# Attention-weighted keys: high and low key halves taken in one wide matmul, with the context's low half rebuilt from two PSUM column ranges

A Trainium2 kernel in raw Bass, reviewed for correctness before it was run.

## The reference

~~~python
import numpy as np
import jax
import jax.numpy as jnp
def _softmax(x, axis=-1):
    return jax.nn.softmax(x, axis=axis)
def _gelu(x):
    return jax.nn.gelu(x, approximate=True)
def _silu(x):
    return jax.nn.silu(x)
def _sigmoid(x):
    return jax.nn.sigmoid(x)
def _layernorm(x, axis=-1, eps=1e-05):
    m = jnp.mean(x, axis=axis, keepdims=True)
    v = jnp.var(x, axis=axis, keepdims=True)
    return (x - m) / jnp.sqrt(v + eps)
def _scatter_add(tgt, idx, src, axis=0):
    return tgt.at[idx].add(src)
def _segment_sum(src, seg, n):
    return jax.ops.segment_sum(src, seg, n)
kernel_name = 'mk_perceiver_d1_seqx_r4_8da7d9'
def setup_inputs(seed: int=0):
    np.random.seed(seed)
    _w = jnp.asarray
    def _rec_inputs():
        import jax
        import jax.numpy as jnp
        _rk = jax.random.key(seed)
        x = -0.0002928 + 1 * jax.random.normal(jax.random.fold_in(_rk, 1), (2, 256, 512), jnp.float32)
        _lenS = 256 - jax.random.randint(jax.random.fold_in(_rk, 7), (2,), 0, max(1, 256 // 4) + 1, jnp.int32)
        _lenS2 = 4096 - jax.random.randint(jax.random.fold_in(_rk, 8), (2,), 0, max(1, 4096 // 4) + 1, jnp.int32)
        _ctx_512P = jax.random.normal(jax.random.fold_in(_rk, 11), (2, 16, 128), jnp.float32)
        _ctx_512c = jax.random.dirichlet(jax.random.fold_in(_rk, 511), 0.3 * jnp.ones((16,), jnp.float32), (2, 4096))
        _ctx_512t = jnp.einsum('bsk,bkd->bsd', _ctx_512c, _ctx_512P)
        _ctx_512t = _ctx_512t * jax.lax.rsqrt(jnp.mean(jnp.square(_ctx_512t)) + 1e-12) * 0.953939
        ctx_512 = 0.000227908 + 0.99994 * (_ctx_512t + 0.3 * jax.random.normal(jax.random.fold_in(_rk, 611), (2, 4096, 128), jnp.float32))
        return (x, ctx_512)
    x, ctx_512 = _rec_inputs()
    def _L0_xattn_setup():
        import jax, jax.numpy as jnp
        import numpy as np
        B, S, L = (2, 256, 256)
        DIM_Q, H, K, D_C, D_CQ, R = (512, 16, 128, 128, 384, 64)
        def _rope_tables(length, dim):
            inv = 1.0 / 10000.0 ** (jnp.arange(0, dim, 2, dtype=jnp.float32) / dim)
            f = jnp.arange(length, dtype=jnp.float32)[:, None] * inv[None, :]
            sin = jnp.repeat(jnp.sin(f), 2, axis=-1)
            cos = jnp.repeat(jnp.cos(f), 2, axis=-1)
            return (sin, cos)
        def _rotate_half(x):
            half = x.shape[-1] // 2
            return jnp.concatenate([-x[..., half:], x[..., :half]], axis=-1)
        def _apply_rope(x, sin, cos):
            return x * cos + _rotate_half(x) * sin
        key = jax.random.key(seed)
        ks = jax.random.split(key, 8)
        return {'hidden_q': jax.random.normal(ks[0], (B, S, DIM_Q), jnp.float32), 'kv_c': jax.random.normal(ks[1], (B, L, D_C), jnp.float32), 'Wq': jax.random.normal(ks[2], (H * K, DIM_Q), jnp.float32) / np.sqrt(DIM_Q).astype(np.float32), 'w_kc_q': jax.random.normal(ks[3], (H, K, D_CQ), jnp.float32) / np.sqrt(K).astype(np.float32), 'w_kc_kv': jax.random.normal(ks[4], (H, K, D_C), jnp.float32) / np.sqrt(K).astype(np.float32), 'W_qr': jax.random.normal(ks[5], (H, D_CQ, R), jnp.float32) / np.float32(np.sqrt(D_CQ) * np.sqrt(R)), 'W_kr': jax.random.normal(ks[6], (H, D_C, R), jnp.float32) / np.sqrt(D_C).astype(np.float32), 'Wo': jax.random.normal(ks[7], (DIM_Q, H * K), jnp.float32) / np.sqrt(H * K).astype(np.float32)}
    _L0_xattn_all = _L0_xattn_setup()
    _L0_xattn_in = {k: v for k, v in _L0_xattn_all.items() if k in ('Wq', 'w_kc_q', 'w_kc_kv', 'W_qr', 'W_kr', 'Wo')}
    del _L0_xattn_all
    def _L0_attn_setup():
        import jax, jax.numpy as jnp
        import numpy as np
        B, N, D = (4, 1024, 512)
        H = 16
        KH = 16
        DK = D // H
        key = jax.random.key(seed)
        kx, kq, kk, kv, ko = jax.random.split(key, 5)
        s = 1.0 / np.sqrt(D).astype(np.float32)
        return {'x': jax.random.normal(kx, (B, N, D), jnp.float32), 'Wq': jax.random.normal(kq, (D, D), jnp.float32) * s, 'Wk': jax.random.normal(kk, (D, D), jnp.float32) * s, 'Wv': jax.random.normal(kv, (D, D), jnp.float32) * s, 'Wo': jax.random.normal(ko, (D, D), jnp.float32) * s}
    _L0_attn_all = _L0_attn_setup()
    _L0_attn_in = {k: v for k, v in _L0_attn_all.items() if k in ('Wq', 'Wk', 'Wv', 'Wo')}
    del _L0_attn_all
    def _L0_ffn_setup():
        import jax, jax.numpy as jnp
        import numpy as np
        DIM = 512
        HID = 1408
        ZERO_POINT = 128.0
        def _qlinear(x, wq, scale):
            W = (wq.astype(jnp.float32) - ZERO_POINT) * scale[:, None]
            return jnp.einsum('bsd,hd->bsh', x, W)
        key = jax.random.key(seed)
        ks = jax.random.split(key, 7)
        B, S = (4, 512)
        sg = jax.random.uniform(ks[1], (HID,)) * (0.02 / np.sqrt(DIM)) + 0.0001
        su = jax.random.uniform(ks[3], (HID,)) * (0.02 / np.sqrt(DIM)) + 0.0001
        sd = jax.random.uniform(ks[5], (DIM,)) * (0.02 / np.sqrt(HID)) + 0.0001
        return {'x': jax.random.normal(ks[0], (B, S, DIM), dtype=jnp.float32), 'wq_gate': jax.random.randint(ks[2], (HID, DIM), 0, 64, dtype=jnp.int32), 's_gate': sg, 'wq_up': jax.random.randint(ks[4], (HID, DIM), 0, 64, dtype=jnp.int32), 's_up': su, 'wq_down': jax.random.randint(ks[6], (DIM, HID), 0, 64, dtype=jnp.int32), 's_down': sd}
    _L0_ffn_all = _L0_ffn_setup()
    _L0_ffn_in = {k: v for k, v in _L0_ffn_all.items() if k in ('wq_gate', 's_gate', 'wq_up', 's_up', 'wq_down', 's_down')}
    del _L0_ffn_all
    return {'x': x, 'ctx_512': ctx_512, 'L0_xattn_Wq': _L0_xattn_in['Wq'], 'L0_xattn_w_kc_q': _L0_xattn_in['w_kc_q'], 'L0_xattn_w_kc_kv': _L0_xattn_in['w_kc_kv'], 'L0_xattn_W_qr': _L0_xattn_in['W_qr'], 'L0_xattn_W_kr': _L0_xattn_in['W_kr'], 'L0_xattn_Wo': _L0_xattn_in['Wo'], 'L0_attn_Wq': _L0_attn_in['Wq'], 'L0_attn_Wk': _L0_attn_in['Wk'], 'L0_attn_Wv': _L0_attn_in['Wv'], 'L0_attn_Wo': _L0_attn_in['Wo'], 'L0_ffn_wq_gate': _L0_ffn_in['wq_gate'], 'L0_ffn_s_gate': _L0_ffn_in['s_gate'], 'L0_ffn_wq_up': _L0_ffn_in['wq_up'], 'L0_ffn_s_up': _L0_ffn_in['s_up'], 'L0_ffn_wq_down': _L0_ffn_in['wq_down'], 'L0_ffn_s_down': _L0_ffn_in['s_down']}
def reference(x, ctx_512, L0_xattn_Wq, L0_xattn_w_kc_q, L0_xattn_w_kc_kv, L0_xattn_W_qr, L0_xattn_W_kr, L0_xattn_Wo, L0_attn_Wq, L0_attn_Wk, L0_attn_Wv, L0_attn_Wo, L0_ffn_wq_gate, L0_ffn_s_gate, L0_ffn_wq_up, L0_ffn_s_up, L0_ffn_wq_down, L0_ffn_s_down):
    import jax
    import jax.numpy as jnp
    def _L0_xattn_ref(hidden_q, kv_c, Wq, w_kc_q, w_kc_kv, W_qr, W_kr, Wo):
        import jax, jax.numpy as jnp
        import numpy as np
        B, S, L = (2, 256, 256)
        DIM_Q, H, K, D_C, D_CQ, R = (512, 16, 128, 128, 384, 64)
        def _rope_tables(length, dim):
            inv = 1.0 / 10000.0 ** (jnp.arange(0, dim, 2, dtype=jnp.float32) / dim)
            f = jnp.arange(length, dtype=jnp.float32)[:, None] * inv[None, :]
            sin = jnp.repeat(jnp.sin(f), 2, axis=-1)
            cos = jnp.repeat(jnp.cos(f), 2, axis=-1)
            return (sin, cos)
        def _rotate_half(x):
            half = x.shape[-1] // 2
            return jnp.concatenate([-x[..., half:], x[..., :half]], axis=-1)
        def _apply_rope(x, sin, cos):
            return x * cos + _rotate_half(x) * sin
        Bv, Sv, _ = hidden_q.shape
        _, Lv, _ = kv_c.shape
        q_hk = (hidden_q @ Wq.T).reshape(Bv, Sv, H, K)
        q_big = jnp.einsum('bshk,hkq->bshq', q_hk, w_kc_q)
        sin_q, cos_q = _rope_tables(Sv, D_CQ)
        q_big = _apply_rope(q_big, sin_q[None, :, None, :], cos_q[None, :, None, :])
        sin_k, cos_k = _rope_tables(Lv, D_C)
        kv_r = _apply_rope(kv_c, sin_k[None], cos_k[None])
        q_r = jnp.einsum('bshq,hqr->bhsr', q_big, W_qr)
        k_r = jnp.einsum('bld,hdr->bhlr', kv_r, W_kr)
        scores = jnp.einsum('bhsr,bhlr->bhsl', q_r, k_r)
        attn = jax.nn.softmax(scores, axis=-1)
        ctx_c = jnp.einsum('bhsl,bld->bhsd', attn, kv_r)
        ctx_lat = jnp.einsum('bhsd,hkd->bhsk', ctx_c, w_kc_kv)
        ctx = ctx_lat.transpose(0, 2, 1, 3).reshape(Bv, Sv, H * K)
        return ctx @ Wo.T
    def _L0_attn_ref(x, Wq, Wk, Wv, Wo):
        import jax, jax.numpy as jnp
        import numpy as np
        B, N, D = (4, 1024, 512)
        H = 16
        KH = 16
        DK = D // H
        b, n, d = x.shape
        q = (x @ Wq).reshape(b, n, H, DK)
        k = (x @ Wk).reshape(b, n, KH, DK)
        v = (x @ Wv).reshape(b, n, KH, DK)
        scores = jnp.einsum('bnhd,bnkd->bnhk', q, k)
        o = jnp.einsum('bnhk,bnkd->bnhd', scores, v)
        return o.reshape(b, n, d) @ Wo
    def _L0_ffn_ref(x, wq_gate, s_gate, wq_up, s_up, wq_down, s_down):
        import jax, jax.numpy as jnp
        import numpy as np
        DIM = 512
        HID = 1408
        ZERO_POINT = 128.0
        def _qlinear(x, wq, scale):
            W = (wq.astype(jnp.float32) - ZERO_POINT) * scale[:, None]
            return jnp.einsum('bsd,hd->bsh', x, W)
        gate = _qlinear(x, wq_gate, s_gate)
        gate = jax.nn.silu(gate)
        up = _qlinear(x, wq_up, s_up)
        return _qlinear(gate * up, wq_down, s_down)
    x = x + _L0_xattn_ref(_layernorm(x, axis=-1), ctx_512, L0_xattn_Wq, L0_xattn_w_kc_q, L0_xattn_w_kc_kv, L0_xattn_W_qr, L0_xattn_W_kr, L0_xattn_Wo)
    x = x + _L0_attn_ref(_layernorm(x, axis=-1), L0_attn_Wq, L0_attn_Wk, L0_attn_Wv, L0_attn_Wo)
    x = x + _L0_ffn_ref(_layernorm(x, axis=-1), L0_ffn_wq_gate, L0_ffn_s_gate, L0_ffn_wq_up, L0_ffn_s_up, L0_ffn_wq_down, L0_ffn_s_down)
    return x
_drawn_inputs = setup_inputs
def setup_inputs(seed=0):
    import zlib
    import numpy as np
    out = dict(_drawn_inputs(seed))
    spreads = {}
    factors = {'L0_ffn_s_gate': 8.0, 'L0_ffn_s_up': 8.0, 'L0_ffn_s_down': 8.0}
    for name, (base, spread) in spreads.items():
        noise = np.random.default_rng([zlib.crc32(name.encode()), seed]).standard_normal(out[name].shape)
        drawn = base * np.exp(spread * noise) if base else spread * noise
        out[name] = jnp.asarray(drawn.astype(out[name].dtype))
    for name, factor in factors.items():
        out[name] = (out[name] * factor).astype(out[name].dtype)
    return out
~~~

## The kernel before

This version passed the check below.

Parts that the change does not touch are left out, as marked.

~~~python
from contextlib import ExitStack
import numpy as np
import concourse.bass as bass
from concourse import mybir
F32 = mybir.dt.float32
F32R = mybir.dt.float32r
F16 = mybir.dt.float16
BF16 = mybir.dt.bfloat16
I32 = mybir.dt.int32
ALU = mybir.AluOpType
ACT = mybir.ActivationFunctionType
AX_X = mybir.AxisListType.X
P = 128
B, S, D = 2, 256, 512
NT = B * S // P
DC = D // P
H = 16
L = 4096
DCQ, R = 384, 64
QC = DCQ // P
CHUNK = 1024
NCH = L // CHUNK
HALF = 512
LB = L // P
TPH = S // P
NSTEP = NCH * TPH
PIECE = 512
NP = L // PIECE
HID = 1408
HC = HID // P
DK = D // H
NG = P // 8
EPS = 1e-5
ZERO_POINT = 128.0
PSCALE = 2.0 ** 14
EXP_BITS = 0x7F800000
EXP_ONE = 1 << 23
AHEAD = 9
FIRST = 5
KEPT = 6
DRAIN = 8
SPLIT_FROM, SPLIT_EVERY = 7, 8
EARLY_SIZES = 4
SPLITS = NP + H
RING = 3
TURNED = 4
SOON = 12
WO_COL = 1 + 2 * H
ROPE_TURNS = (1, 0, 2)
ROPE_STEPS = 9
NQT = B * H * TPH
def build(nc, x, ctx_kv, wq_t, w_kcq, w_qr, w_kr, w_kckv, wo_t, cos_q, sin_q, cos_k, sin_k,
          w_mix, w_gu, w_dn, s_gu, s_dn, out):
    with ExitStack() as stack:
        def sem(name):
            return stack.enter_context(nc.semaphore(name))
        def sb(st, name, shape, dt=F32):
            return st.enter_context(nc.sbuf_tensor(name, shape, dt))
        ps_s = stack.enter_context(nc.psum_tensor("ps_s", [P, 4, HALF], F32))
        ps_t = stack.enter_context(nc.psum_tensor("ps_t", [P, 2, HALF], F32))
        ps_o = stack.enter_context(nc.psum_tensor("ps_o", [P, 2, HALF], F32))
# ... lines 62 to 87 left out
        with ExitStack() as keys:
# ... lines 89 to 94 left out
            bound = sb(keys, "bound", [P, WO_COL + 1])
            power = sb(keys, "power", [P, 4, WO_COL + 1], I32)
            kscale = power[:, 2, 0:1].bitcast(F32)
            kunscale = power[:, 3, 0:1].bitcast(F32)
            wscale = power[:, 2, WO_COL:WO_COL + 1].bitcast(F32)
            wunscale = power[:, 3, WO_COL:WO_COL + 1].bitcast(F32)
            unscale = sb(keys, "unscale", [P, H])
            against = sb(keys, "against", [P, H])
            with ExitStack() as once:
                x_in1 = sb(once, "x_in1", [P, NT, D])
            with ExitStack() as st:
                xnT_hi = sb(st, "xnT_hi", [P, DC, B * S], F32R)
                xnT_lo = sb(st, "xnT_lo", [P, DC, B * S], F32R)
            kt1 = sb(keys, "kt1", [P, NP, 2, PIECE], F16)
            with ExitStack() as st:
                cs_k = sb(st, "cs_k", [P, 2, 2, PIECE])
                krot = sb(st, "krot", [P, B, PIECE])
                with ExitStack() as once:
                    wq_s = sb(once, "wq_s", [P, 2, DC, P])
                wq_lo = sb(st, "wq_lo", [P, 2, DC, P], F32R)
                wq_hi = sb(st, "wq_hi", [P, 2, DC, P], F32R)
                wkcq_s = sb(st, "wkcq_s", [P, 2, DCQ])
                wkckv_s = sb(st, "wkckv_s", [P, 2, P])
                wot_s = sb(st, "wot_s", [P, 2, D])
                cosq = sb(st, "cosq", [P, QC, S])
                sinq = sb(st, "sinq", [P, QC, S])
                qhk = sb(st, "qhk", [P, 2, B * S])
                qrot = sb(st, "qrot", [P, 2, QC, B * S])
                wqr_s = sb(st, "wqr_s", [P, 2, 2, QC, R])
                wkr_s = sb(st, "wkr_s", [P, 2, P])
                qr_s = sb(st, "qr_s", [P, B * S])
                q_size = sb(st, "q_size", [P, B * S], BF16)
                qcos = sb(st, "qcos", [P, 3, QC, B * S])
                xn = qcos[:, :, :, :].rearrange("p i c s -> p (i c s)")[:, 0:NT * D]\
                    .rearrange("p (t d) -> p t d", d=D)
            with ExitStack() as st:
                nmax = sb(st, "nmax", [P, 2, NCH])
                nrow = sb(st, "nrow", [P, 2, 1])
                rsum = sb(st, "rsum", [P, 2, NCH])
                pair_sum = sb(st, "pair_sum", [P, 2])
                lsum = sb(st, "lsum", [P, 2, 1])
                lrec = sb(st, "lrec", [P, 2, 1])
                q_raw = sb(st, "q_raw", [P, P])
                q_hi = sb(st, "q_hi", [P, 3, P], F16)
                q_lo = sb(st, "q_lo", [P, 3, P], F16)
                whole = sb(st, "whole", [P, 40])
                prob = sb(st, "prob", [P, 2, CHUNK])
                sized = sb(st, "sized", [P, KEPT, CHUNK])
                p_both = sb(st, "p_both", [P, RING, 2, CHUNK], F16)
                c_both = sb(st, "c_both", [P, 2, TPH, 2, P], F16)
                pt_both = sb(st, "pt_both", [P, TURNED, 2, CHUNK // P, P], F16)
                a_size = sb(st, "a_size", [P, B * S], BF16)
        xres = sb(stack, "xres", [P, NT, D])
        late = sb(stack, "late", [P, H, P])
        with ExitStack() as st:
            wdn_raw = sb(st, "wdn_raw", [P, HC, D], I32)
        with ExitStack() as st:
            wdn = sb(st, "wdn", [P, HC, D], F32R)
            yn = sb(st, "yn", [P, 2, D])
            nT_hi = sb(st, "nT_hi", [P, DC, TPH, P], F32R)
            nT_lo = sb(st, "nT_lo", [P, DC, TPH, P], F32R)
            wmix_hi = sb(st, "wmix_hi", [P, 3 * DC * D], F32R)
            qT = sb(st, "qT", [P, NG, P])
            kT = sb(st, "kT", [P, NG, P])
            vT = sb(st, "vT", [P, NG, P])
            vtok = sb(st, "vtok", [P, TPH, NG, DK])
            same = sb(st, "same", [P, TPH, 4, P])
            gact = late[:, 0:4, :].rearrange("p (i a) s -> p i (a s)", i=2)
            hid = late[:, 4:8, :].rearrange("p (i a) s -> p i (a s)", i=2)
            dsc = late[:, 8:12, :].rearrange("p a s -> p (a s)")
            sdn = late[:, 12:16, :].rearrange("p a s -> p (a s)")
            sgu = sb(st, "sgu", [P, HC, 2])
            mixT = sb(st, "mixT", [P, 2 * DC, P])
        kt = (kt0, kt1)
        wmix = kvr[:, :, :].rearrange("p b c -> p (b c)")
        hT_hi, hT_lo = hT[:, 0, :], hT[:, 1, :]
        x_in = [sem(f"x_in{i}") for i in range(2)]
        x_again = [sem(f"x_again{t}") for t in range(NT)]
        tab_in = sem("tab_in")
        cs_in = [sem(f"cs_in{i}") for i in range(2)]
        wq_in = [sem(f"wq_in{i}") for i in range(2)]
        wkcq_in = [sem(f"wkcq_in{i}") for i in range(2)]
        wrest_in = [sem(f"wrest_in{i}") for i in range(2)]
        wqr_in = [sem(f"wqr_in{i}") for i in range(2)]
        const_ok = sem("const_ok")
        st_ln = sem("st_ln")
        var_ok = sem("var_ok")
        rstd_ok = sem("rstd_ok")
        nmr_ok = sem("nmr_ok")
# ... lines 184 to 186 left out
        xnT_ok = sem("xnT_ok")
        wqh_ok = sem("wqh_ok")
        wq_ok = sem("wq_ok")
        a_done = sem("a_done")
        b_done = sem("b_done")
        r_done = sem("r_done")
        d_done = sem("d_done")
        c_done = sem("c_done")
        qhk_ok = sem("qhk_ok")
        qr_ok = sem("qr_ok")
        d_ok = sem("d_ok")
        qabs_ok = sem("qabs_ok")
        rope = sem("rope")
        kmax_ok = sem("kmax_ok")
        qsum_ok = sem("qsum_ok")
        wsum_ok = sem("wsum_ok")
        bound_mm = sem("bound_mm")
        bound_ok = sem("bound_ok")
        power_ok = sem("power_ok")
        krope = sem("krope")
        kt_in = [sem(f"kt_in{c}") for c in range(NCH)]
        kt_next = sem("kt_next")
        knh_done = sem("knh_done")
        kn_done = sem("kn_done")
        s_done = sem("s_done")
        m_done = sem("m_done")
        exp_done = sem("exp_done")
        pt_in = [sem(f"pt_in{i}") for i in range(TURNED)]
        hi_done = sem("hi_done")
        lo_done = sem("lo_done")
        pv_done = sem("pv_done")
        nrow_done = sem("nrow_done")
        pair_ok = sem("pair_ok")
        lsum_ok = sem("lsum_ok")
        lrec_ok = sem("lrec_ok")
        ctx_half = sem("ctx_half")
        ctx_done = sem("ctx_done")
        ctx_in = [sem(f"ctx_in{i}") for i in range(2)]
        split_raw = sem("split_raw")
        split_half = sem("split_half")
        wo_done = sem("wo_done")
        qh_done = sem("qh_done")
        q_scaled = sem("q_scaled")
        q_ready = sem("q_ready")
        wmix_in = [sem(f"wmix_in{m}") for m in range(4)]
        wdn_in = sem("wdn_in")
        wgu_in = [sem(f"wgu_in{j}") for j in range(HC)]
        full = sem("full")
        out_full = sem("out_full")
        out_free = sem("out_free")
        wmixh_ok = sem("wmixh_ok")
        wmixl_ok = sem("wmixl_ok")
        vh_ok = sem("vh_ok")
        act_free = sem("act_free")
        dve_free = sem("dve_free")
        res_ok = sem("res_ok")
        part_ok = sem("part_ok")
        yn_ok = sem("yn_ok")
        period_ok = sem("period_ok")
        mask_mm = sem("mask_mm")
        mask_ok = sem("mask_ok")
        wdn_ok = sem("wdn_ok")
        wgu_ok = sem("wgu_ok")
        gact_ok = sem("gact_ok")
        nh_ok = sem("nh_ok")
        hid_ok = sem("hid_ok")
        hh_ok = sem("hh_ok")
        h_ok = sem("h_ok")
        dsc_ok = sem("dsc_ok")
        y_ok = sem("y_ok")
        y_out = sem("y_out")
        block = stack.enter_context(nc.Block())
        x_v = x.rearrange("b (u p) d -> p (b u) d", p=P)
# ... lines 260 to 268 left out
        def split_place(k):
            if k < NP:
                return kvr[:, 1, k * PIECE:(k + 1) * PIECE], kn[:, 1, k, 0, :], kn[:, 1, k, 1, :], kscale
            h = k - NP
            return wo_abs[:, h * D:(h + 1) * D], wo16[:, h, 0, :], wo16[:, h, 1, :], wscale
# ... lines 274 to 293 left out
        KN_DONE = B * NP
        NCHUNK = NQT * NCH
        T0 = 4 * H
        @block.sync
        def _(sp):
# ... lines 299 to 355 left out
            def turn_keys(b, p, done):
                sp.wait_ge(kn_done, b * NP + p + 1)
                sp.dma_start(kt[b][:, p].rearrange("d a (c l) -> d (a c) l", l=P),
                             kn[:, b, p].rearrange("l a k -> l (a k)"), transpose=True).then_inc(done, 16)
            for p in range(NP):
                turn_keys(0, p, kt_in[p // 2])
            def turn_contexts(p):
                sp.wait_ge(ctx_done, 2 * (p + 1))
                sp.dma_start(ctx16[:, 2 * p:2 * p + 2].rearrange("d t a q -> d (t a) q"),
                             c_both[:, p % 2].rearrange("q t a d -> q (t a d)"), transpose=True)\
# ... lines 366 to 397 left out
        def _(pool):
# ... lines 399 to 410 left out
            def inverse_root(t0, n, done):
                pool.wait_ge(var_ok, done)
                nc.gpsimd.tensor_tensor(rstd[:, t0:t0 + n], mv[:, t0:t0 + n, 1], mhalf[:, 0:n],
                                        ALU.pow).then_inc(rstd_ok, 1)
            def norm_root(norm):
                k, t = NORMS.index(norm), norm[1]
                inverse_root(t, 1, 2 + k)
                pool.wait_ge(rstd_ok, 2 + k)
                nc.gpsimd.tensor_scalar(nmr[:, t:t + 1], mv[:, t, 0:1], rstd[:, t:t + 1], -1.0,
                                        ALU.mult, ALU.mult).then_inc(nmr_ok, 1)
            inverse_root(0, NT, 1)
            def kv_rope(p, i, k):
# ... lines 423 to 427 left out
                for a in range(2):
                    nc.gpsimd.tensor_tensor(rot[:, :, :, a, :], halves[:, :, :, 1 - a, :],
                                            sn[:, :, a, :].unsqueeze(1).to_broadcast([P, B, PIECE // P, P // 2]),
                                            ALU.mult).then_inc(krope, 1)
                pool.drain()
                nc.gpsimd.tensor_tensor(kv, kv, cs_k[:, i, 0, :].unsqueeze(1).to_broadcast([P, B, PIECE]),
                                        ALU.mult).then_inc(krope, 1)
                pool.drain()
                nc.gpsimd.tensor_tensor(kv, kv, krot[:, :, :], ALU.add).then_inc(krope, 1)
                pool.drain()
            with pool.Fori(0, NP // 2) as pair:
                kv_rope(2 * pair, 0, pair + 1)
                kv_rope(2 * pair + 1, 1, pair + 1)
            def split_keys(p):
                cols = slice(p * PIECE, (p + 1) * PIECE)
                nc.gpsimd.tensor_tensor(kn_raw[:, :], kvr[:, 0, cols], kscale.to_broadcast([P, PIECE]),
                                        ALU.mult).then_inc(knh_done, 1)
                pool.drain()
                nc.gpsimd.tensor_copy(kn[:, 0, p, 0, :], kn_raw[:, :]).then_inc(knh_done, 1)
                pool.drain()
                nc.gpsimd.tensor_tensor(kn[:, 0, p, 1, :], kn_raw[:, :], kn[:, 0, p, 0, :],
                                        ALU.subtract).then_inc(kn_done, 1)
                pool.drain()
            def split_query(t):
                i, h = t % 3, t // TPH % H
                nc.gpsimd.tensor_tensor(q_raw[:, :], qctx[:, t * P:(t + 1) * P],
                                        power[:, 2, 1 + h:2 + h].bitcast(F32).to_broadcast([P, P]),
                                        ALU.mult).then_inc(q_scaled, 1)
                pool.drain()
                if t >= 3:
                    pool.wait_ge(s_done, NCH * (t - 2))
                nc.gpsimd.tensor_copy(q_hi[:, i, :], q_raw[:, :]).then_inc(qh_done, 1)
                pool.drain()
                nc.gpsimd.tensor_tensor(q_lo[:, i, :], q_raw[:, :], q_hi[:, i, :], ALU.subtract).then_inc(q_ready, 1)
                pool.drain()
            def row_sum(t):
                i = t % 2
                pool.wait_ge(exp_done, NCH * (t + 1))
                nc.gpsimd.tensor_tensor(pair_sum[:, :], rsum[:, i, 0:2], rsum[:, i, 2:4], ALU.add).then_inc(pair_ok, 1)
                pool.wait_ge(pair_ok, t + 1)
                nc.gpsimd.tensor_scalar(lsum[:, i, :], pair_sum[:, 0:1], pair_sum[:, 1:2], PSCALE, ALU.add,
                                        ALU.mult).then_inc(lsum_ok, 1)
                pool.wait_ge(lsum_ok, t + 1)
                if t >= 2:
                    pool.wait_ge(ctx_done, t - 1)
                nc.gpsimd.tensor_tensor(lrec[:, i, :], lsum[:, i, :], minus[:, :], ALU.pow).then_inc(lrec_ok, 1)
            pool.wait_ge(power_ok, 4)
            pool.wait_ge(mask_mm, 1)
# ... lines 476 to 492 left out
        def _(act):
            act.dma_start(x_in1[:, 2:4, :], x_v[:, 2:4, :]).then_inc(x_in[1], 16)
            act.wait_ge(mask_mm, 1)
            nc.scalar.copy(mask[:, :], ps_o[:, 0, 0:P]).then_inc(mask_ok, 1)
            def round_wq(i, k):
                act.wait_ge(wq_in[i], 16 * k)
# ... lines 499 to 502 left out
            def take_d(h):
                act.wait_ge(d_done, h + 1)
                nc.scalar.copy(wo_abs[:, h * D:(h + 1) * D], ps_o[:, 1, :]).then_inc(d_ok, 1)
            def take_qr(p):
                act.wait_ge(r_done, p + 1)
                nc.scalar.copy(qr_s[:, :], ps_o[:, 0, :] if p == H // 2 - 1 else ps_t[:, 1, :]).then_inc(qr_ok, 1)
            def take_qabs(p):
                act.wait_ge(c_done, 2 * p + 2)
# ... lines 511 to 596 left out
            def take_context(t):
# ... lines 598 to 602 left out
                nc.scalar.mul(c_both[:, p % 2, t % TPH, 0, :], ps_o[:, t % 2, 0:P],
                              lrec[:, t % 2, :]).then_inc(ctx_half, 1)
            for n in range(NCHUNK):
                exponents(n)
# ... lines 607 to 625 left out
            take_context(NQT - 1)
            def normalise(norm):
                k, t = NORMS.index(norm), norm[1]
                act.wait_ge(nmr_ok, k + 1)
# ... lines 630 to 655 left out
            def mixed(t, j):
# ... lines 657 to 659 left out
                last.then_inc(act_free, 1)
            def norm_columns(norm):
                t = norm[1]
                act.wait_ge(full, FULL[norm])
                nc.scalar.copy(nT_hi[:, :, t % 2, :],
                               bank(norm).rearrange("p (c s) -> p c s", c=DC)).then_inc(nh_ok, 1)
            def shift_gu(j):
                n = 2 * DC * P
# ... lines 668 to 744 left out
        def _(dve):
# ... lines 746 to 751 left out
            dve.wait_ge(st_ln, 2 * NT)
            nc.vector.tensor_scalar(mv[:, :, 1], mv[:, :, 1], EPS, None, ALU.add).then_inc(var_ok, 1)
            def wq_low(h, i):
                dve.wait_ge(wqh_ok, h + 1)
                nc.vector.tensor_tensor(wq_lo[:, i, :, :], wq_s[:, i, :, :], wq_hi[:, i, :, :].bitcast(F32),
                                        ALU.subtract).then_inc(wq_ok, 1)
            wq_low(0, 0)
            dve.wait_ge(rstd_ok, 1)
            for t in range(NT):
                nc.vector.tensor_scalar(xn[:, t, :], x_in1[:, t, :], mv[:, t, 0:1], rstd[:, t:t + 1],
                                        ALU.subtract, ALU.mult).then_inc(xn_ok, 1)
            def q_rope(h):
                q = ps_s[:, 0:QC, :].rearrange("p c (b s) -> p c b s", b=B)
# ... lines 765 to 773 left out
                def by_cosine(c):
                    nc.vector.tensor_tensor(q[:, c], q[:, c], cosq[:, c, :].unsqueeze(1).to_broadcast([P, B, S]),
                                            ALU.mult).then_inc(rope, 1)
                def add(c):
                    nc.vector.tensor_tensor(o[:, c], q[:, c], r[:, c], ALU.add).then_inc(rope, 1)
                dve.wait_ge(b_done, QC * h + 1)
                by_sine(1, whole, whole).then_inc(rope, 1)
# ... lines 781 to 802 left out
            for c in range(DC):
                dve.wait_ge(xnTh_ok, c + 1)
                nc.vector.tensor_tensor(xnT_lo[:, c, :], ps_s[:, c, :], xnT_hi[:, c, :].bitcast(F32),
                                        ALU.subtract).then_inc(xnT_ok, 1)
            wq_low(1, 1)
            dve.wait_ge(tab_in, 32)
# ... lines 809 to 818 left out
            def powers(k, c0, c1, done):
# ... lines 820 to 823 left out
                nc.vector.tensor_scalar(power[:, 1, c0:c1], power[:, 0, c0:c1], float(15 * EXP_ONE), -1.0, ALU.max,
                                        ALU.mult).then_inc(power_ok, 1)
                dve.wait_ge(power_ok, done + 2)
                nc.vector.tensor_scalar(power[:, 2, c0:c1], power[:, 1, c0:c1], float(268 * EXP_ONE), None,
                                        ALU.add).then_inc(power_ok, 1)
                nc.vector.tensor_scalar(power[:, 3, c0:c1], power[:, 1, c0:c1], -1.0, -float(14 * EXP_ONE), ALU.mult,
                                        ALU.add).then_inc(power_ok, 1)
            def back_to_scores(k, c0, c1, last, done):
                powers(k, c0, last, done)
                dve.wait_ge(power_ok, done + 4)
                heads = slice(c0 - 1, c1 - 1)
                nc.vector.tensor_scalar(unscale[:, heads], power[:, 3, c0:c1].bitcast(F32), kunscale, None,
                                        ALU.mult).then_inc(power_ok, 1)
                dve.wait_ge(power_ok, done + 5)
                nc.vector.tensor_scalar(against[:, heads], unscale[:, heads], -1.0, None, ALU.mult).then_inc(power_ok, 1)
            def largest_weights():
                dve.wait_ge(bound_ok, 3)
                nc.vector.tensor_reduce(bound[:, WO_COL:WO_COL + 1], bound[:, 1 + H:WO_COL], AX_X,
                                        ALU.max).then_inc(power_ok, 1)
                dve.wait_ge(power_ok, 4 + 6 + 1)
            powers(0, 0, 1, 0)
            for h in range(NP + 4, H):
                wq_low(h, h % 2)
                q_rope(h - 1)
            back_to_scores(1, 1, 1 + SOON, 1 + SOON, 4)
            q_rope(H - 1)
            def take_lo(n):
                dve.wait_ge(hi_done, n + 1)
                nc.vector.scalar_tensor_tensor(out=p_lo(n), in0=prob[:, n % 2, :], scalar=PSCALE,
                                               in1=p_hi(n), op0=ALU.mult, op1=ALU.subtract).then_inc(lo_done, 1)
            def chunk_maximum(n):
                dve.wait_ge(s_done, n + 1)
                i, c = n // NCH % 2, n % NCH
                if c == 0 and n >= 2 * NCH:
                    dve.wait_ge(nrow_done, n // NCH - 1)
                h = head_of(n)
                if n >= KEPT:
                    dve.wait_ge(exp_done, n - KEPT + 1)
                nc.vector.tensor_scalar(sized[:, n % KEPT, :], flat(slot(n)), against[:, h:h + 1], None, ALU.mult,
                                        ALU.min, accum_out=nmax[:, i, c:c + 1]).then_inc(m_done, 1)
            def row_maximum(t):
                dve.wait_ge(m_done, NCH * (t + 1))
                if t >= 2:
                    dve.wait_ge(exp_done, NCH * (t - 1))
                nc.vector.tensor_reduce(nrow[:, t % 2, :], nmax[:, t % 2, :], AX_X, ALU.min).then_inc(nrow_done, 1)
            def low_half(k):
                dve.wait_ge(split_half, k + 1)
                _, hi, lo, _ = split_place(k)
                nc.vector.tensor_tensor(lo, kn_raw[:, :], hi, ALU.subtract)\
                  .then_inc(kn_done if k < NP else wo_done, 1)
            def context_low(t):
                dve.wait_ge(ctx_half, t + 1)
                c = c_both[:, t // TPH % 2, t % TPH]
                nc.vector.scalar_tensor_tensor(out=c[:, 1, :], in0=ps_o[:, t % 2, 0:P], scalar=lrec[:, t % 2, :],
                                               in1=c[:, 0, :], op0=ALU.mult, op1=ALU.subtract).then_inc(ctx_done, 1)
            def layer_norm(norm):
                k = NORMS.index(norm)
                kind, t = norm
                if kind == "x":
                    dve.wait_ge(x_again[t], 16)
                    if t < 3:
                        dve.wait_ge(full, FULL["c", t])
                    else:
                        dve.wait_ge(out_full, 1)
                    nc.vector.scalar_tensor_tensor(out=xres[:, t, :], in0=out_bank(t), scalar=un_out[:, :],
                                                   in1=xres[:, t, :], op0=ALU.mult, op1=ALU.add).then_inc(out_free, 1)
                    dve.wait_ge(out_free, t + 1)
                else:
                    dve.wait_ge(full, FULL["mo", t])
                    nc.vector.tensor_tensor(xres[:, t, :], bank(("mo", t)), xres[:, t, :],
                                            ALU.add).then_inc(dve_free, 1)
                    dve.wait_ge(dve_free, FREE["mo", t])
                nc.vector.bn_stats(stats[:, t, :], xres[:, t, :]).then_inc(st_ln, 1)
                dve.wait_ge(st_ln, 2 * NT + 2 * k + 1)
                nc.vector.bn_aggr(mv[:, t, :], stats[:, t, :]).then_inc(st_ln, 1)
                dve.wait_ge(st_ln, 2 * NT + 2 * k + 2)
                nc.vector.tensor_scalar(mv[:, t, 1:2], mv[:, t, 1:2], EPS, None, ALU.add).then_inc(var_ok, 1)
            def look_ahead(n):
                chunk_maximum(n)
                if n % NCH == NCH - 1:
                    row_maximum(n // NCH)
            for n in range(FIRST):
                look_ahead(n)
            for n in range(NCHUNK):
                if n + FIRST < NCHUNK:
                    look_ahead(n + FIRST)
                if n % NCH == 1 and n >= 2 * NCH:
                    context_low(n // NCH - 2)
                take_lo(n)
                k = (n - SPLIT_FROM) // SPLIT_EVERY
                if 0 <= k < SPLITS and (n - SPLIT_FROM) % SPLIT_EVERY == 2:
                    low_half(k)
                if n == 4 * NCH + 2:
                    largest_weights()
                    back_to_scores(2, 1 + SOON, 1 + H, WO_COL + 1, 4 + 6 + 1)
                    nc.vector.tensor_scalar(un_out[:, :], wunscale, kunscale, None, ALU.mult).then_inc(power_ok, 1)
            context_low(NQT - 2)
            context_low(NQT - 1)
# ... lines 922 to 940 left out
            def mix_low(m):
                dve.wait_ge(wmixh_ok, m + 1)
                cols = slice(m * DC * D, (m + 1) * DC * D)
                nc.vector.tensor_tensor(wmix_lo[:, cols], wmix[:, cols], wmix_hi[:, cols].bitcast(F32),
                                        ALU.subtract).then_inc(wmixl_ok, 1)
            def same_token(t, j):
                dve.wait_ge(full, FULL["s", t, j])
                if j:
                    dve.wait_ge(full, FULL["o", t, j - 1])
                nc.vector.tensor_tensor(same[:, t % 2, :, :], bank(("s", t, j)).rearrange("p (g s) -> p g s", g=4),
                                        mask[:, :].unsqueeze(1).to_broadcast([P, 4, P]), ALU.mult).then_inc(dve_free, 1)
            def norm_low(norm):
                t = norm[1]
                dve.wait_ge(nh_ok, NORM_TURNS.index(norm) + 1)
                nc.vector.tensor_tensor(nT_lo[:, :, t % 2, :], bank(norm).rearrange("p (c s) -> p c s", c=DC),
                                        nT_hi[:, :, t % 2, :].bitcast(F32), ALU.subtract).then_inc(dve_free, 1)
            def gate_up(p, j):
                n = HC * p + j
# ... lines 959 to 961 left out
                nc.vector.scalar_tensor_tensor(out=hid[:, n % 2, :], in0=bank(("gu", p, j))[:, S:2 * S],
                                               scalar=sgu[:, j, 1:2], in1=gact[:, n % 2, :], op0=ALU.mult,
                                               op1=ALU.mult).then_inc(dve_free, 1)
            def hidden_low(p, j):
                n = HC * p + j
                dve.wait_ge(hh_ok, n + 1)
                cols = slice(j * S, (j + 1) * S)
                nc.vector.tensor_tensor(hT_lo[:, cols], hid[:, n % 2, :], hT_hi[:, cols].bitcast(F32),
                                        ALU.subtract).then_inc(h_ok, 1)
            def finish(t):
                dve.wait_ge(full, FULL["down", t])
                if t:
                    dve.wait_ge(y_ok, t)
                nc.vector.tensor_tensor(dsc, bank(("down", t)), sdn, ALU.mult).then_inc(dve_free, 1)
                dve.wait_ge(dve_free, FREE["down", t])
                nc.vector.tensor_tensor(xres[:, t, :], dsc, xres[:, t, :], ALU.add).then_inc(y_ok, 1)
            dve.wait_ge(mask_ok, 1)
            layer_norm(("x", 0))
# ... lines 980 to 1032 left out
        def _(pe):
            pe.wait_ge(const_ok, 5)
            pe.wait_ge(period_ok, 2)
            nc.tensor.matmul(ps_o[:, 0, 0:P], period, period, start=True, stop=True).then_inc(mask_mm, 1)
            def q_head(h, i, first=False):
                pe.wait_ge(wq_ok, h + 1)
                if not first:
# ... lines 1040 to 1047 left out
                last.then_inc(a_done, 1)
            def q_wide(h, i, k, first=False):
                pe.wait_ge(wkcq_in[i], 16 * k)
                pe.wait_ge(qhk_ok, h + 1)
# ... lines 1052 to 1106 left out
            for p in range(H // 2 - 1):
# ... lines 1108 to 1111 left out
                if p == 4:
                    pe.wait_ge(qabs_ok, 2 * p)
                    pe.wait_ge(kmax_ok, NP + 1)
                    add_up(ps_o[:, 0, 0:1], kmax[:, NP:NP + 1])
                if p == 6:
                    pe.wait_ge(qsum_ok, SOON)
                    add_up(ps_o[:, 0, 0:SOON], qsum[:, 0:SOON])
                q_wide(2 * p + 3, 1, p + 2)
                if 2 * p + 4 < H:
                    q_head(2 * p + 4, 0)
                value_weights(2 * p + 3)
                q_absorbed(p)
            def free_slot(k):
                if k >= RING:
                    pe.wait_ge(m_done, k - RING + 1)
                elif k == 0:
                    pe.wait_ge(qhk_ok, H)
                    pe.wait_ge(qr_ok, H // 2 - 1)
                else:
                    pe.wait_ge(rope, ROPE_STEPS * H)
                    pe.wait_ge(qabs_ok, H - 2)
            def scores(n):
                b, t, c = n // (NCHUNK // B), n // NCH, n % NCH
                free_slot(n)
                if c == 0:
                    pe.wait_ge(q_ready, t + 1)
                if t == 0:
                    pe.wait_ge(kt_in[c], 16 * 2)
                elif n == NCHUNK // B:
                    pe.wait_ge(kt_next, 16 * NP)
                for a in range(2):
                    o = slot(n)[:, a, :]
                    hi, lo = kt[b][:, 2 * c + a, 0, :], kt[b][:, 2 * c + a, 1, :]
                    nc.tensor.matmul(o, q_hi[:, t % 3, :], hi, start=True, stop=False)
                    nc.tensor.matmul(o, q_hi[:, t % 3, :], lo, start=False, stop=False)
                    last = nc.tensor.matmul(o, q_lo[:, t % 3, :], hi, start=False, stop=True)
                last.then_inc(s_done, 1)
            def weighed_keys(n):
                b, t, c = n // (NCHUNK // B), n // NCH, n % NCH
                if c == 0 and t >= 2:
                    pe.wait_ge(ctx_done, t - 1)
                if n < NCH:
                    pe.wait_ge(kn_done, 2 * (n + 1))
                elif n == NCHUNK // B:
                    pe.wait_ge(kn_done, KN_DONE)
                o = ps_o[:, t % 2, 0:P]
                pe.wait_ge(pt_in[n % TURNED], 16 * (n // TURNED + 1))
                pt_hi, pt_lo = pt_both[:, n % TURNED, 0], pt_both[:, n % TURNED, 1]
                per = PIECE // P
                for k in range(CHUNK // P):
                    p, keys = 2 * c + k // per, slice(k % per * P, (k % per + 1) * P)
                    nc.tensor.matmul(o, pt_hi[:, k, :], kn[:, b, p, 0, keys], start=(n % NCH + k == 0), stop=False)
                    nc.tensor.matmul(o, pt_hi[:, k, :], kn[:, b, p, 1, keys], start=False, stop=False)
                for k in range(CHUNK // P):
                    p, keys = 2 * c + k // per, slice(k % per * P, (k % per + 1) * P)
                    last = nc.tensor.matmul(o, pt_lo[:, k, :], kn[:, b, p, 0, keys], start=False,
                                            stop=(c == NCH - 1 and k == CHUNK // P - 1))
                last.then_inc(pv_done, 1)
            scores(0)
            scores(1)
            scores(2)
            scores(3)
            q_rotated(H // 2 - 1)
            scores(4)
            scores(5)
            q_absorbed(H // 2 - 1)
            for n in range(6, AHEAD):
                scores(n)
            pe.wait_ge(qabs_ok, H)
            def empty(item):
                k = TAIL.index(item)
                if k >= BANKS:
                    before = TAIL[k - BANKS]
                    if before[0] == "c":
                        pe.wait_ge(out_free, before[1] + 1)
                    elif before[0] in ACT_TAKES or before[:2] in ACT_TAKES:
                        pe.wait_ge(act_free, FREE[before])
                    else:
                        pe.wait_ge(dve_free, FREE[before])
                elif k == 6:
                    pe.wait_ge(ctx_done, NQT)
                else:
                    pe.wait_ge(m_done, NCHUNK)
                return bank(item)
            def context_head(t, h):
                if h == 0:
                    for i in range(2):
                        pe.wait_ge(ctx_in[i], 16 * (NQT // 8) * (t // TPH + 1))
                    if t < 3:
                        empty(("c", t))
                    else:
                        pe.wait_ge(ctx_done, NQT)
                    pe.wait_ge(wo_done, H)
                n = ctx_tile(t, h) // P
                o = out_bank(t)
                nc.tensor.matmul(o, ctx16[:, n, 0, :], wo16[:, h, 0, :], start=(h == 0), stop=False)
                nc.tensor.matmul(o, ctx16[:, n, 0, :], wo16[:, h, 1, :], start=False, stop=False)
                last = nc.tensor.matmul(o, ctx16[:, n, 1, :], wo16[:, h, 0, :], start=False, stop=(h == H - 1))
                if h == H - 1:
                    last.then_inc(full if t < 3 else out_full, 1)
            for n in range(NCHUNK):
                if n == 3 * NCH:
                    pe.wait_ge(ctx_done, 2)
                    pe.wait_ge(qsum_ok, H)
                    pe.wait_ge(wsum_ok, H)
# ... lines 1217 to 1371 left out
MIX_EARLY = _pair("s", 0, 0) + _pair("vt", 0)
# ... lines 1373 to 1375 left out
LATE = _pair("s", 1, 0) + _gate_up(0, 0, 1) + _pair("vt", 1) + _pair("s", 1, 1) + _gate_up(0, 1, 2)
# ... lines 1377 to 1379 left out
TAIL = ([("c", 0), ("c", 1), ("c", 2), ("x", 0), ("x", 1)] + _mix_in(0, "qkv")
        + MIX_EARLY + [("x", 2), ("mo", 0), ("x", 3), ("mo", 1)] + _mix_in(1, "qkv") + [("f", 0), ("f", 1)] + LATE
        + [("f", 2), ("f", 3), ("down", 0), ("down", 1)] + _gate_up(1, 0, HC) + [("down", 2), ("down", 3)])
BANKS = 7
EARLY_GU = 4
ACT_TAKES = ("q", "vt", ("o", 0), ("o", 2))
FULL = {item: k + 1 for k, item in enumerate(TAIL)}
FREE = {}
# ... lines 1388 to 1390 left out
NORMS = [("x", 0), ("x", 1), ("x", 2), ("x", 3), ("f", 0), ("f", 1), ("f", 2), ("f", 3)]
NORM_TURNS = NORMS
# ... lines 1393 to 1402 left out
def kernel(x, ctx_512, L0_xattn_Wq, L0_xattn_w_kc_q, L0_xattn_w_kc_kv, L0_xattn_W_qr, L0_xattn_W_kr,
# ... lines 1404 to 1442 left out
    for name, a in ins.items():
        a = np.ascontiguousarray(a)
        arrays[f"{name}_dram"] = a
        aps[name] = nc.dram_tensor(f"{name}_dram", list(a.shape), mybir.dt.from_np(a.dtype), kind="ExternalInput").ap()
    out = nc.dram_tensor("out_dram", [B, S, D], F32, kind="ExternalOutput").ap()
# ... lines 1448 to 1451 left out
~~~

## The change

The weighted sum of the keys multiplied each turned high probability block by the high keys and then by the low keys, in two 128-column matmuls into the same PSUM columns. The new form sends both key halves through one 256-column matmul, so the high product lands in columns 0:P and the low product in P:2P of the same bank. `context_low` then adds the second range back in two VectorE steps through a small SBUF buffer, `c_rest`. The aim is fewer matmul instructions and weight loads on the PE for the same split-precision context.

~~~diff
--- before.py
+++ after.py
@@ -143,8 +143,9 @@
                 p_both = sb(st, "p_both", [P, RING, 2, CHUNK], F16)
                 c_both = sb(st, "c_both", [P, 2, TPH, 2, P], F16)
                 pt_both = sb(st, "pt_both", [P, TURNED, 2, CHUNK // P, P], F16)
                 a_size = sb(st, "a_size", [P, B * S], BF16)
+                c_rest = sb(st, "c_rest", [P, 2, P])
         xres = sb(stack, "xres", [P, NT, D])
         late = sb(stack, "late", [P, H, P])
         with ExitStack() as st:
             wdn_raw = sb(st, "wdn_raw", [P, HC, D], I32)
@@ -219,8 +220,9 @@
         pair_ok = sem("pair_ok")
         lsum_ok = sem("lsum_ok")
         lrec_ok = sem("lrec_ok")
         ctx_half = sem("ctx_half")
+        ctx_rest = sem("ctx_rest")
         ctx_done = sem("ctx_done")
         ctx_in = [sem(f"ctx_in{i}") for i in range(2)]
         split_raw = sem("split_raw")
         split_half = sem("split_half")
@@ -872,11 +874,14 @@
                 nc.vector.tensor_tensor(lo, kn_raw[:, :], hi, ALU.subtract)\
                   .then_inc(kn_done if k < NP else wo_done, 1)
             def context_low(t):
                 dve.wait_ge(ctx_half, t + 1)
-                c = c_both[:, t // TPH % 2, t % TPH]
-                nc.vector.scalar_tensor_tensor(out=c[:, 1, :], in0=ps_o[:, t % 2, 0:P], scalar=lrec[:, t % 2, :],
-                                               in1=c[:, 0, :], op0=ALU.mult, op1=ALU.subtract).then_inc(ctx_done, 1)
+                c, norm = c_both[:, t // TPH % 2, t % TPH], lrec[:, t % 2, :]
+                nc.vector.scalar_tensor_tensor(out=c_rest[:, t % 2, :], in0=ps_o[:, t % 2, P:2 * P], scalar=norm,
+                                               in1=c[:, 0, :], op0=ALU.mult, op1=ALU.subtract).then_inc(ctx_rest, 1)
+                dve.wait_ge(ctx_rest, t + 1)
+                nc.vector.scalar_tensor_tensor(out=c[:, 1, :], in0=ps_o[:, t % 2, 0:P], scalar=norm,
+                                               in1=c_rest[:, t % 2, :], op0=ALU.mult, op1=ALU.add).then_inc(ctx_done, 1)
             def layer_norm(norm):
                 k = NORMS.index(norm)
                 kind, t = norm
                 if kind == "x":
@@ -1153,16 +1158,16 @@
                 if n < NCH:
                     pe.wait_ge(kn_done, 2 * (n + 1))
                 elif n == NCHUNK // B:
                     pe.wait_ge(kn_done, KN_DONE)
+                both = ps_o[:, t % 2, 0:2 * P].rearrange("q (a d) -> q a d", a=2)
                 o = ps_o[:, t % 2, 0:P]
                 pe.wait_ge(pt_in[n % TURNED], 16 * (n // TURNED + 1))
                 pt_hi, pt_lo = pt_both[:, n % TURNED, 0], pt_both[:, n % TURNED, 1]
                 per = PIECE // P
                 for k in range(CHUNK // P):
                     p, keys = 2 * c + k // per, slice(k % per * P, (k % per + 1) * P)
-                    nc.tensor.matmul(o, pt_hi[:, k, :], kn[:, b, p, 0, keys], start=(n % NCH + k == 0), stop=False)
-                    nc.tensor.matmul(o, pt_hi[:, k, :], kn[:, b, p, 1, keys], start=False, stop=False)
+                    nc.tensor.matmul(both, pt_hi[:, k, :], kn[:, b, p, :, keys], start=(n % NCH + k == 0), stop=False)
                 for k in range(CHUNK // P):
                     p, keys = 2 * c + k // per, slice(k % per * P, (k % per + 1) * P)
                     last = nc.tensor.matmul(o, pt_lo[:, k, :], kn[:, b, p, 0, keys], start=False,
                                             stop=(c == NCH - 1 and k == CHUNK // P - 1))
~~~

## The check

The check is the build for the chip, then a run in the instruction-level simulator with its race detector on. The run must end, and the outputs must be finite and agree with the reference within bounds. The ways it can end:

A. it passes
B. a data race: two accesses to the same memory (SBUF, PSUM or DRAM) that nothing orders, a PSUM bank conflict among them
C. a semaphore race: a wait that different increments can meet, or an increment or clear that is not ordered with a wait and can change what the wait sees
D. deadlock or hang: instructions wait on each other for ever, whether the build finds the cycle, the simulator stops, or the run times out
E. NaN or inf turns up in an output or on the way
F. wrong values: finite, but they differ from the reference by more than the check allows
G. a read of memory that was never written or still holds another tile's data, or an access out of bounds
H. the build refuses the kernel: no space, an operand or instruction that the hardware rules do not allow, or a check of the builder such as low-precision accumulation
I. the chip stops the program with an error

## The review, before the run

**PSUM accumulation (least trust).** `ps_o[:, t % 2]` is one 2 KiB bank, and `both` takes 256 of its 512 fp32 columns.
- The only `start=True` is at `n % NCH + k == 0`, on the wide matmul. It clears the bank's bits and overwrites all 256 columns, so no stale or unwritten value survives in P:2P.
- The other 31 wide matmuls of a query tile accumulate. The 32 `pt_lo` matmuls add only into 0:P, whose bits are set.
- `stop=True` now comes only on a matmul covering 0:P, so columns P:2P never see a stop of their own. The Trainium skill's PSUM page says the last flag has no hardware effect. A group check kept per column, rather than per bank, would be the one way this fails.

**Bank reuse.**
- `pv_done` rides on the last `pt_lo` matmul, and the PE completes in order, so the wide products are in by then.
- ACT reads 0:P and raises `ctx_half`. DVE waits `ctx_half >= t + 1` before either of its reads.
- `ctx_done` moved to the second DVE instruction, behind `dve.wait_ge(ctx_rest, t + 1)`. The PE's `ctx_done >= t - 1` for t >= 2 therefore covers the P:2P read as well.
- Before the loop, the shown readers `take_d` and the last `take_qr` read whole `ps_o` banks, so their ordering already had to cover P:2P.
- At `n == 3 * NCH` the PE waits `ctx_done >= 2`, apparently for a sum in bank 1 whose lines are hidden. Its reader already had to be ordered against matmuls into that bank, or the old version would have had a bank conflict.
- In the tail, bank index 6 and `out_bank(3)` wait `ctx_done >= NQT`.

**Semaphore counts.** `ctx_rest` rises once per tile, 64 in all, and is waited at t + 1 by its own engine right after the producer. `ctx_done` still rises once per tile, so the SP, Pool and PE thresholds keep their meaning. No new cross-engine wait exists, so no cycle forms.

**`c_rest`.** DVE alone writes and reads it.
- Slot t % 2 is rewritten at t + 2 only after `ctx_half >= t + 3`. That needs `weighed_keys` of t + 2, which waited `ctx_done >= t + 1`.
- `lrec` is safe likewise: Pool overwrites its slot only behind `ctx_done`.

**Space and aliasing.** `c_rest` is 1 KiB, allocated last, so no other buffer shifts.
- The attention scope grows to about 66.3 KiB. The earlier scope at the same base is about 75 KiB, so the peak does not rise.
- By these sizes `c_rest` lies over `qcos`. Its first write follows `ctx_half`, after PE scores that waited `rope >= ROPE_STEPS * H` and after all `q_rotated` matmuls.
- In the tail, offsets put it past `qT`, probably over `vtok` or `kT`. Those are filled after the PE's `ctx_done >= NQT` wait. Meeting the DMA-filled `sgu` would need about 23 KiB of hidden `keys` buffers, which looks unlikely.

**Shapes and operand rules.**
- `kn[:, b, p, :, keys]` is [128, 2, 128] with a middle step of 512. `both` is [128, 2, 128], and N = 256 fits one bank.
- Both operands are fp16.
- Each DVE instruction has one PSUM tensor input. The other is SBUF, as the skill's PSUM page requires.
- Low keys are ready: `kn_done` rises after the low half, and the waits are unchanged.

**Numerics.**
- `c_rest = rest*norm - c_hi`, then `c_lo = o*norm + c_rest`, which is (o + rest)*norm - c_hi. That is the old residual, with the sign right.
- `c_hi` is now rounded from `o` without `rest`. The low half absorbs this, since `rest` is about 2^-11 of the context or less.
- The extra fp32 rounding is about 2^-24 of `c_hi`, well below the fp16 pair's resolution.

Chances: A 84%, B 5%, C 1%, D 1%, E 1%, F 3%, G 2%, H 2%, I 1%.

Forecast: A.

## The result

The version passed the check. It also gave the right result on a Trainium2 chip.

## An earlier try

An earlier version of this change failed with a data race:

~~~text
RaceCondition: Single-core race (core 0)
WRITE(c_rest) without proper synchronization with prior op READ(c_rest) which is DVE instruction #946, but this WRITE is only synchronized with DVE instructions through #945.
Prior Instruction I-6899 : DVE TensorScalarPtr wait:S[ctx_rest]>=63 out=[dt.float16@c_both_set+640:[[1024, 128], [1, 128]]] in=[dt.float32@ps_o_set:[[1024, 128], [1, 128]], dt.float32@lrec_set:[[2, 128], [1, 1]], dt.float32@c_rest_set:[[128, 128], [1, 128]]] op0=AluOpType.mult reverse0=False op1=AluOpType.add reverse1=False apply_transpose=False is_tensor_scalar_addr=False is_scalar_tensor_tensor=True is_tensor_tensor_scan=False negate_second_output=False  update:S[ctx_done]++1
Current Instruction I-6901 : DVE TensorScalarPtr wait:S[ctx_half]>=64 out=[dt.float32@c_rest_set:[[128, 128], [1, 128]]] in=[dt.float32@ps_o_set+640:[[1024, 128], [1, 128]], dt.float32@lrec_set+1:[[2, 128], [1, 1]], dt.float16@c_both_set+768:[[1024, 128], [1, 128]]] op0=AluOpType.mult reverse0=False op1=AluOpType.subtract reverse1=False apply_transpose=False is_tensor_scalar_addr=False is_scalar_tensor_tensor=True is_tensor_tensor_scan=False negate_second_output=False  update:S[ctx_rest]++1
~~~

From that version to this one:

~~~diff
--- before.py
+++ after.py
@@ -138,19 +138,19 @@
                 q_hi = sb(st, "q_hi", [P, 3, P], F16)
                 q_lo = sb(st, "q_lo", [P, 3, P], F16)
                 whole = sb(st, "whole", [P, 40])
                 prob = sb(st, "prob", [P, 2, CHUNK])
                 sized = sb(st, "sized", [P, KEPT, CHUNK])
                 p_both = sb(st, "p_both", [P, RING, 2, CHUNK], F16)
                 c_both = sb(st, "c_both", [P, 2, TPH, 2, P], F16)
                 pt_both = sb(st, "pt_both", [P, TURNED, 2, CHUNK // P, P], F16)
                 a_size = sb(st, "a_size", [P, B * S], BF16)
-                c_rest = sb(st, "c_rest", [P, P])
+                c_rest = sb(st, "c_rest", [P, 2, P])
         xres = sb(stack, "xres", [P, NT, D])
         late = sb(stack, "late", [P, H, P])
         with ExitStack() as st:
             wdn_raw = sb(st, "wdn_raw", [P, HC, D], I32)
         with ExitStack() as st:
             wdn = sb(st, "wdn", [P, HC, D], F32R)
             yn = sb(st, "yn", [P, 2, D])
             nT_hi = sb(st, "nT_hi", [P, DC, TPH, P], F32R)
             nT_lo = sb(st, "nT_lo", [P, DC, TPH, P], F32R)
@@ -870,23 +870,23 @@
                 nc.vector.tensor_reduce(nrow[:, t % 2, :], nmax[:, t % 2, :], AX_X, ALU.min).then_inc(nrow_done, 1)
             def low_half(k):
                 dve.wait_ge(split_half, k + 1)
                 _, hi, lo, _ = split_place(k)
                 nc.vector.tensor_tensor(lo, kn_raw[:, :], hi, ALU.subtract)\
                   .then_inc(kn_done if k < NP else wo_done, 1)
             def context_low(t):
                 dve.wait_ge(ctx_half, t + 1)
                 c, norm = c_both[:, t // TPH % 2, t % TPH], lrec[:, t % 2, :]
-                nc.vector.scalar_tensor_tensor(out=c_rest[:, :], in0=ps_o[:, t % 2, P:2 * P], scalar=norm,
+                nc.vector.scalar_tensor_tensor(out=c_rest[:, t % 2, :], in0=ps_o[:, t % 2, P:2 * P], scalar=norm,
                                                in1=c[:, 0, :], op0=ALU.mult, op1=ALU.subtract).then_inc(ctx_rest, 1)
                 dve.wait_ge(ctx_rest, t + 1)
                 nc.vector.scalar_tensor_tensor(out=c[:, 1, :], in0=ps_o[:, t % 2, 0:P], scalar=norm,
-                                               in1=c_rest[:, :], op0=ALU.mult, op1=ALU.add).then_inc(ctx_done, 1)
+                                               in1=c_rest[:, t % 2, :], op0=ALU.mult, op1=ALU.add).then_inc(ctx_done, 1)
             def layer_norm(norm):
                 k = NORMS.index(norm)
                 kind, t = norm
                 if kind == "x":
                     dve.wait_ge(x_again[t], 16)
                     if t < 3:
                         dve.wait_ge(full, FULL["c", t])
                     else:
                         dve.wait_ge(out_full, 1)
~~~

## Which parts matter

Each of these was run through the same check:

- the change without its part at lines 876 to 878 (from `c = c_both[:, t // TPH % 2, t % TPH]`) of the kernel before: passed the check
- the change without its part at lines 1163 to 1164 (from `nc.tensor.matmul(o, pt_hi[:, k, :], kn[:, b, p, 0, keys], start=(n % N`) of the kernel before: passed the check

## Why

**`c_rest`, the place an earlier try broke.** That try had one buffer, `[P, P]`, and the detector stopped at the last pair of calls, `context_low(NQT - 2)` then `context_low(NQT - 1)`, with t = 62 and t = 63.
- The read waited `ctx_rest>=63` and the next write waited `ctx_half>=64`.
- DVE had observed its own stream only "through #945"; the read was #946. By the waits, #945 is the `c_rest` write of t = 62.
- `ctx_half >= 64` does not help. Tile 63's `weighed_keys` waited only `ctx_done >= 62`, which is `context_low(61)`.

With `c_rest[:, t % 2, :]`, t = 63 overwrites the slot that t = 61 read, and that same `ctx_done >= 62` covers the read. `pe.wait_ge(ctx_done, t - 1)` reaches two tiles back, so it orders the reuse of two slots and not of one. The printed report is for the last pair of calls; none is printed for the pairs inside the loop. ACT's own wait for the products lies in lines left out. A wait on `ctx_done` in `context_low` could also order a single slot; not run.

**Write then read within one call.** `dve.wait_ge(ctx_rest, t + 1)` orders the second instruction after the first. The Trainium skill's "VectorE: DVE Perf Modes" page reports stale data for a same-engine read after a write with no semaphore between. Removing the wait: not run.

**PSUM columns P:2P.** The first wide matmul of a tile has `start=True` (`n % NCH + k == 0`) and covers all 256 columns, so it clears the bits and overwrites both ranges. The other 31 wide matmuls accumulate, and the `pt_lo` matmuls touch only 0:P. No stop flag lands on P:2P, and the pass shows that the build and simulator accept this.

**Reuse of the bank.** `ctx_done` is raised by the second VectorE instruction, which waits for the first. The PE's wait therefore covers both PSUM reads. Raising it on the first would have left the 0:P read unordered; not run.

**Numerics.** `c_rest` is rest·norm − c_hi, and adding o·norm gives (o + rest)·norm − c_hi, the form of the old residual, with c_hi now rounded from o alone. The check says little about the rest term:
- With the old `context_low` and the wide matmul, P:2P is never read, so the product of high probabilities and low keys is dropped. That run passed.
- With the two old matmuls and the new `context_low`, 0:P already holds the full sum and P:2P keeps whatever an earlier phase left. That run passed too. The bytes had been written, since `take_d` and the last `take_qr` read whole `ps_o` banks, so no unwritten read arises.

A likely reason for the second pass is that `norm` carries a factor 2^-14 from `PSCALE` while `kscale` lifts the keys, so leftovers of modest size nearly vanish. The size of those leftovers is not shown.

**Not settled.** A wrong sign on rest, or a wrong column range for it, might also pass; not run. A wrong sign on c_hi would be of the context's own size and should fail; not run. The place of `c_rest` against later buffers depends on lines left out; the pass and the chip result are the evidence there.

## On a chip

The version also gave the right result on a Trainium2 chip, so no difference between simulator and chip is known here. The passes are weak evidence that the P:2P term is right: a simulator run that dropped it passed, and the bounds of the chip comparison are not shown. This rests on the code and the left-out runs.

## The review in hindsight

The forecast was right. The deciding step was the `c_rest` count: "Slot t % 2 is rewritten at t + 2 only after `ctx_half >= t + 3`. That needs `weighed_keys` of t + 2, which waited `ctx_done >= t + 1`." The single-buffer try had the same waits, but they reach two tiles back and one buffer needs an order from one tile to the next. The review's numbers are correct for two slots.

The review gave least trust to the missing stop flag on P:2P, which did no harm; the earlier try had raced over the number of `c_rest` slots, which this version already had right. One weakness remains. The review checked the sign of the residual and put `rest` at "about 2^-11 of the context or less", but did not ask whether the check can see a term of that size. The run that dropped the term passed, so a pass carries little weight for that arithmetic.

## What to carry to other kernels

When a change adds a scratch buffer on one engine, find how many trips back the existing waits order the buffer's last read, and check that the buffer has no fewer slots than that. Count it at the calls after the loop too, where two uses can stand back to back. Program order on VectorE did not satisfy the race detector for a write after a read. When a change moves a small correction term, ask whether the check would notice its loss; here it did not.
